# A change to a kernel

A Trainium2 kernel in raw Bass. Each change is traced through the code before it is run; then its result is given, and at the end why.

## The kernel

This version passes the check below. Parts that the changes do not touch are left out, as marked.

~~~python
from contextlib import ExitStack
import numpy as np
import concourse.bass as bass
from concourse import mybir
ALU = mybir.AluOpType
ACT = mybir.ActivationFunctionType
AX = mybir.AxisListType
F32 = mybir.dt.float32
F32R = mybir.dt.float32r
BF16 = mybir.dt.bfloat16
I32 = mybir.dt.int32
U32 = mybir.dt.uint32
P = 128
EPS = 1e-5
HEADS = 8
DH = 64
SCALE = 1.0 / (DH ** 0.5 * float(np.log(20)))
def spread_blocks(sp, blocks, rows, landed):
    for a in range(4):
        sp.dma_start(blocks[a * 32:(a + 1) * 32], rows[:, bass.ts(a, P)]).then_inc(landed, 16)
def turn_blocks(nc, turned, blocks):
    return nc.vector.transpose(turned.rearrange("p c (i q) -> p q c i", q=4),
                               blocks.rearrange("p q (i c) -> p q c i", c=turned.shape[1]))
def part_sum(part):
    return 32 if part == 2 else 16
def load_part(sp, weights, part, w, landed):
    f = weights["f"][part]
    if part < 2:
        sp.dma_start(f[:, :, :], w.rearrange("(p c) h -> p c h", p=P)).then_inc(landed, 16)
        return
    m = f.shape[1] - 1
    H = w.shape[0]
    sp.dma_start(f[:, 0:m, :], w[0:m * P].rearrange("(m p) n -> p m n", p=P)).then_inc(landed, 16)
    sp.dma_start(f[0:H - m * P, m, :], w[m * P:H]).then_inc(landed, 16)
def split_high(nc, weights, part, p, made):
    f, hi = weights["f"][part], weights["hi"][p][part]
    if part < 2:
        nc.scalar.activation(hi[:, :, :], f[:, :, :], ACT.Copy).then_inc(made, 1)
        return
    m, r = f.shape[1] - 1, weights["last_rows"]
    nc.scalar.activation(hi[:, 0:m, :], f[:, 0:m, :], ACT.Copy).then_inc(made, 1)
    nc.scalar.activation(hi[0:r, m, :], f[0:r, m, :], ACT.Copy).then_inc(made, 1)
def split_low(nc, weights, part, p, made):
    f, hi, lo = weights["f"][part], weights["hi"][p][part], weights["lo"][p][part]
    if part < 2:
        nc.vector.tensor_tensor(lo[:, :, :], f[:, :, :], hi[:, :, :].bitcast(F32), ALU.subtract).then_inc(made, 1)
        return
    m, r = f.shape[1] - 1, weights["last_rows"]
    nc.vector.tensor_tensor(lo[:, 0:m, :], f[:, 0:m, :], hi[:, 0:m, :].bitcast(F32), ALU.subtract).then_inc(made, 1)
    nc.vector.tensor_tensor(lo[0:r, m, :], f[0:r, m, :], hi[0:r, m, :].bitcast(F32), ALU.subtract).then_inc(made, 1)
def attention_block(nc, ctx, dims, dram, keep):
    B, C, L = dims["B"], dims["C"], dims["L"]
    NH = B * HEADS
    NT = B * C // P
    KC = L // P
    def sb(name, shape, dt=F32):
        return ctx.enter_context(nc.sbuf_tensor(name, shape, dt))
    def sem(name):
        return ctx.enter_context(nc.semaphore(name))
# ... lines 60 to 62 left out
    E, H = dims["E"], dims["H"]
# ... lines 64 to 99 left out
    ps_max = ctx.enter_context(nc.psum_tensor("ps_max", [P, 2, L], F32))
    ps_s = ctx.enter_context(nc.psum_tensor("ps_s", [P, KC, L], F32))
    ps_o = [ctx.enter_context(nc.psum_tensor(f"ps_o{p}", [P, L], F32)) for p in range(2)]
# ... lines 103 to 161 left out
    def within(i, p, ahead=0):
        return not isinstance(i, int) or 0 <= 2 * i + p + ahead < NH
    block = ctx.enter_context(nc.Block("attention"))
    @block.sync
    def _(sp):
        def load(i, b):
            for p in range(2):
                if not isinstance(i, int) or i >= 1:
                    heads = 2 * i + (p - 1)
                    if not isinstance(i, int):
# ... lines 172 to 178 left out
                for half in head_rows:
                    sp.dma_start(kd[p][half, :], c_rows[2 * i + p]).then_inc(k_landed[p], 16)
            if not isinstance(i, int) or i >= 2:
                pairs = i - 1 if isinstance(i, int) else sp.snap(i - 1)
                sp.wait_ge(v_made, pairs)
# ... lines 184 to 186 left out
        def store(t, b, rows):
# ... lines 188 to 191 left out
            if not isinstance(t, int):
                sp.sem_inc(sp_passed, 1)
            if not isinstance(t, int) or t >= 2:
                sp.wait_ge(blocks_turned, turned)
            if not isinstance(t, int):
                sp.sem_inc(sp_passed, 1)
            spread_blocks(sp, x_blocks[b], x_hat[rows], blocks_landed if rows < 2 else last_landed)
            sp.dma_start(xn_rows[bass.ts(t, P), :], x_hat[rows][:, :]).then_inc(xhat_stored, 16)
        def load_x1(tiles):
            rows = dram["x"].rearrange("b (t p) l -> p (b t) l", p=P)
            sp.dma_start(x1[:, tiles, :], rows[:, tiles]).then_inc(x1_landed, 16)
# ... lines 203 to 227 left out
    def _(pool):
# ... lines 229 to 234 left out
        def inverse_sigma(made, count, mean_var, out):
            nc.gpsimd.tensor_scalar(var_e[:, :], mean_var[:, 1:2], EPS, None, ALU.add).then_inc(rstd_step, 1)
            pool.wait_ge(rstd_step, count * 2 + 1)
            nc.gpsimd.tensor_tensor(out[:, 0:1], var_e[:, :], minus_half[:, :], ALU.pow).then_inc(rstd_step, 1)
            pool.wait_ge(rstd_step, count * 2 + 2)
            pool.sem_inc(pool_passed, 1)
            nc.gpsimd.tensor_scalar(out[:, 1:2], mean_var[:, 0:1], out[:, 0:1], -1.0, ALU.mult,
                                    ALU.mult).then_inc(made, 1)
# ... lines 243 to 261 left out
        def add_attention(i):
            pool.wait_ge(attn_made, i + 1)
            nc.gpsimd.tensor_tensor(x1[:, i, :], x1[:, i, :], attn[:, :], ALU.add).then_inc(x1_made, 1)
            pool.wait_ge(x1_made, i + 1)
            pool.sem_inc(pool_passed, 1)
        def tile_sigma(t, calls):
            if not isinstance(t, int) or t >= 1:
                pool.wait_ge(xhat_made, t)
            pool.wait_ge(stats2_made, t + 1)
            pool.sem_inc(pool_passed, 1)
            inverse_sigma(rstd2_made, calls, mv2, rstd2)
        for n in range(3):
            queries(n // 2, n % 2, n)
        def pair(i, calls):
            later = within(i, 0, 3)
            if later:
                queries(i + 1, 1, calls)
            if isinstance(i, int) and i == 1:
                pool.wait_ge(x1_landed, 32)
            if not isinstance(i, int) or i >= 1:
                add_attention(i - 1)
            if within(i, 0, 4):
                queries(i + 2, 0, calls + 1)
            if not isinstance(i, int) or i >= 1:
                tile_sigma(i - 1, calls + 2 if within(i, 0, 4) else calls + 1 if later else calls)
        pair(0, 3)
# ... lines 288 to 296 left out
    def _(act):
        def highs(i, p):
            act.wait_ge(k_landed[p], 32 * (i + 1))
            if not isinstance(i, int) or i >= 1:
                act.wait_ge(s_ready, 2 * (2 * i + p - 1))
            nc.scalar.activation(k_hl[p][:, :], kd[p][:, :], ACT.Copy).then_inc(khi_made, 1)
            act.wait_ge(rstd_made, 2 * i + p + 1)
            act.wait_ge(x_landed[p], 32 * (i + 1))
            nc.scalar.activation(q_hi[p][:, :], xd[p][:, :], ACT.Identity, scale=rstd[p][:, 0:1],
                                 bias=rstd[p][:, 1:2]).then_inc(qhi_made, 1)
            nc.scalar.activation(k_h1[p][0:DH, :], kd[p][0:DH, :], ACT.Copy).then_inc(kh1_made, 1)
        def max_row(i, p):
            act.wait_ge(row_ready, 2 * i + p + 1)
            nc.scalar.activation(q_lo[p][DH:DH + 1, :], ps_max[DH:DH + 1, 0, :], ACT.Copy).then_inc(row_made, 1)
        def exponents(i, p):
            if not isinstance(i, int) or i >= 1:
                act.wait_ge(pv_done, 2 * i + p - 1)
            for half in range(2):
                c = slice(half * KC // 2, (half + 1) * KC // 2)
                act.wait_ge(s_ready, 2 * (2 * i + p) + half + 1)
                act.sem_inc(act_passed, 1)
                nc.scalar.activation(probs[p][:, c, :], ps_s[:, c, :], ACT.Exp,
                                     scale=s_pair[:, bass.ts(i, 1)]).then_inc(exp_done, 1)
        def numerators(i, p):
            act.wait_ge(pv_done, 2 * i + p + 1)
            if not isinstance(i, int) or i >= 1:
                act.wait_ge(attn_made, i)
            rows = head_rows[p]
            nc.scalar.activation(numer[rows, :], ps_o[p][rows, :], ACT.Copy).then_inc(numer_made, 1)
        def tile_norm(t, b):
            act.wait_ge(rstd2_made, t + 1)
            if not isinstance(t, int) or t >= 1 and b < 2:
                act.wait_ge(xhat_stored, 16 * t)
                act.wait_ge(blocks_landed, 64 * t)
            nc.scalar.activation(x_hat[b][:, :], x1[:, bass.ts(t, 1), :].rearrange("p o l -> p (o l)"), ACT.Identity,
                                 scale=rstd2[:, 0:1], bias=rstd2[:, 1:2]).then_inc(xhat_made, 1)
        def tile_copy(t):
            act.wait_ge(blocks_turned, t + 1)
            nc.scalar.activation(xt[:, :, bass.ts(t, P)], x_turned[:, :, :], ACT.Copy).then_inc(xt_made, 1)
        def step(i, p, b):
            if within(i, p, -1):
                numerators(*((i - 1, 1) if p == 0 else (i, 0)))
            if within(i, p, 1):
                exponents(*((i, 1) if p == 0 else (i + 1, 0)))
            if within(i, p, 3):
                highs(*((i + 1, 1) if p == 0 else (i + 2, 0)))
            if within(i, p, 2):
                max_row(i + 1, p)
            if p == 0 and within(i, p, -4):
                tile_norm(i - 2, b)
            if p and within(i, p, -7):
                tile_copy(i - 3)
        def weights_high(part):
            act.wait_ge(w_landed[part], part_sum(part))
            split_high(nc, weights, part, 0, whi_made)
# ... lines 352 to 357 left out
        nc.scalar.activation(gate_t[:, :, :], ps_o[1][:, 0:KC * E].rearrange("p (c e) -> p c e", c=KC),
                             ACT.Copy).then_inc(gate_made, 1)
        max_row(0, 0)
        act.wait_ge(scale_made, 1)
# ... lines 362 to 380 left out
        def logits(q):
            act.wait_ge(logits_ready, q + 1)
            nc.scalar.activation(logits_t[:, bass.ts(q, L)], ps_max[0:E, q % 2, :], ACT.Copy).then_inc(logits_made, 1)
        logits(0)
        tile_copy(NT - 3)
# ... lines 386 to 391 left out
    def _(dve):
# ... lines 393 to 408 left out
        def head_stats(i, p):
            dve.wait_ge(x_landed[p], 32 * (i + 1))
            nc.vector.bn_stats(stats[p][:, :], xd[p][:, :]).then_inc(stats_raw, 1)
            if not isinstance(i, int) or i >= 1:
                dve.wait_ge(rstd_made, 2 * i + p - 1)
            dve.wait_ge(stats_raw, 2 * i + p + 1)
            dve.sem_inc(dve_passed, 1)
            nc.vector.bn_aggr(mv[p][:, :], stats[p][:, :]).then_inc(stats_made, 1)
        def values(i, b, turns):
            dve.wait_ge(rows_landed[b], 64 * (turns + 1))
            if not isinstance(i, int) or i >= 2:
                dve.wait_ge(pv_done, 2 * i - 2)
            for p in range(2):
                last = nc.vector.transpose(v_t[b][:, :, 2 * p, :].rearrange("p c (g j) -> p g c j", g=2),
                                           k_rows[b][:, 2 * p:2 * p + 2, :].rearrange("p g (j c) -> p g c j", c=KC))
            last.then_inc(v_made, 1)
        def take_max(i, p, half):
            dve.wait_ge(max_ready, 2 * (2 * i + p) + half + 1)
            nc.vector.tensor_reduce(qmax[p][:, 2 * half:2 * half + 2], ps_max[:, :, :], AX.X,
                                    ALU.max).then_inc(max_taken, 1)
        def spread_max(i, p):
            dve.wait_ge(max_taken, 2 * (2 * i + p) + 2)
            if not isinstance(i, int) or i >= 1 or p:
                dve.wait_ge(row_ready, 2 * i + p)
            nc.vector.tensor_tensor(diag[:, :, :], neg_ident[:, :].unsqueeze(1).to_broadcast([P, KC, P]),
                                    qmax[p][:, :].unsqueeze(2).to_broadcast([P, KC, P]),
                                    ALU.mult).then_inc(diag_made, 1)
        def turn_sums(i, p):
            dve.wait_ge(pv_done, 2 * i + p + 1)
            if not isinstance(i, int) or i >= 1:
                dve.wait_ge(recip_made, 2 * i - 1)
            nc.vector.transpose(sums_t[head_rows[p], :], ps_o[p][head_rows[1 - p], :]).then_inc(sums_turned, 1)
        def normalize(i):
            dve.wait_ge(sums_turned, 2 * i + 2)
            nc.vector.reciprocal(recip_col[:, :],
                                 sums_t[:, :].rearrange("p (b c) -> p b c", c=32)[:, :, 0]).then_inc(recip_made, 1)
            dve.wait_ge(recip_made, 2 * i + 1)
            nc.vector.transpose(recip[:, :],
                                recip_col[:, :].unsqueeze(2).to_broadcast([P, L // 32, 32])).then_inc(recip_made, 1)
            dve.wait_ge(recip_made, 2 * i + 2)
            dve.wait_ge(numer_made, 2 * i + 2)
            if not isinstance(i, int) or i >= 1:
                dve.wait_ge(x1_made, i)
            nc.vector.tensor_tensor(attn[:, :], numer[:, :], recip[:, :], ALU.mult).then_inc(attn_made, 1)
        def tile_stats(t):
            dve.wait_ge(x1_made, t + 1)
            if not isinstance(t, int) or t >= 1:
                dve.wait_ge(rstd2_made, t)
            nc.vector.bn_stats(stats2[:, :], x1[:, t, :]).then_inc(stats2_raw, 1)
            dve.wait_ge(stats2_raw, t + 1)
            dve.sem_inc(dve_passed, 1)
            nc.vector.bn_aggr(mv2[:, :], stats2[:, :]).then_inc(stats2_made, 1)
        def tile_turn(t, b):
            if isinstance(t, int) and t == NT - 1:
                dve.wait_ge(last_landed, 64)
            else:
                dve.wait_ge(blocks_landed, 64 * (t + 1))
            if not isinstance(t, int) or t >= 1:
                dve.wait_ge(xt_made, t)
            turn_blocks(nc, x_turned[:, :, :], x_blocks[b]).then_inc(blocks_turned, 1)
# ... lines 469 to 484 left out
        def step(i, p, b, turns):
            if within(i, p, -1):
                turn_sums(*((i - 1, 1) if p == 0 else (i, 0)))
            if within(i, p, 2):
                take_max(i + 1, p, 0)
            if within(i, p, 3):
                head_stats(*((i + 1, 1) if p == 0 else (i + 2, 0)))
            if within(i, p, 2):
                take_max(i + 1, p, 1)
                spread_max(i + 1, p)
            if p == 0 and within(i, p, -1):
                normalize(i - 1)
            if p and within(i, p, -2):
                tile_stats(i - 1)
            if p and within(i, p, -7):
                tile_turn(i - 3, 1 - b)
            if p and within(i, p, 1):
                values(i + 1, 1 - b, turns + b)
        for i in range(4):
# ... lines 504 to 509 left out
        def weights_low(part):
            dve.wait_ge(whi_made, part + 1)
            split_low(nc, weights, part, 0, wlo_made)
# ... lines 513 to 519 left out
        weights_low(1)
        tile_turn(NT - 3, 1)
        tile_stats(NT - 1)
        tile_turn(NT - 2, 0)
        dve.wait_ge(whi_made, 4)
        weights_low(2)
        tile_turn(NT - 1, 1)
    @block.tensor
    def _(pe):
        def max_scores(i, p, half):
            pe.wait_ge(klo_made, 2 * i + p + 1)
            pe.wait_ge(qhi_made, 2 * i + p + 1)
            if half or p or not isinstance(i, int) or i >= 1:
                pe.wait_ge(max_taken, 2 * (2 * i + p) + half)
            if half == 0 and (p or not isinstance(i, int) or i >= 1):
                pe.wait_ge(row_made, 2 * i + p)
            for j in range(2):
                last = nc.tensor.matmul(ps_max[:, j, :], q_hi[p][:, bass.ts(2 * half + j, P)], k_hl[p][:, :],
                                        start=True, stop=True)
            last.then_inc(max_ready, 1)
        def spread_row(i, p):
            pe.wait_ge(diag_made, 2 * i + p + 1)
            nc.tensor.matmul(ps_max[:, 0, :], ones_r[:, :], diag[:, :, :], start=True,
                             stop=True).then_inc(row_ready, 1)
        def chunk_keys(k, c, rows):
            return k[0:rows, c:L:KC]
        def scores_high(i, p):
            if p or not isinstance(i, int) or i >= 1:
                pe.wait_ge(exp_done, 2 * (2 * i + p))
            for c in range(KC):
                nc.tensor.matmul(ps_s[:, c, :], chunk_keys(k_hl[p], c, P), q_hi[p][:, :], start=True, stop=False)
        def scores_low(i, p):
            pe.wait_ge(row_made, 2 * i + p + 1)
            pe.wait_ge(kh1_made, 2 * i + p + 1)
            pe.wait_ge(qlo_made, 2 * i + p + 1)
            for c in range(KC):
                last = nc.tensor.matmul(ps_s[:, c, :], chunk_keys(k_h1[p], c, 96), q_lo[p][0:96, :],
                                        start=False, stop=True)
                if c % 2:
                    last.then_inc(s_ready, 1)
        def weigh_values(i, p, b, chunks):
            for c in chunks:
                if c == 0:
                    pe.wait_ge(v_made, i + 1)
                    if not isinstance(i, int) or i >= 1:
                        pe.wait_ge(numer_made, 2 * i + p - 1)
                        pe.wait_ge(sums_turned, 2 * i + p - 1)
                    elif p:
                        pe.wait_ge(gate_made, 1)
                if c % 2 == 0:
                    pe.wait_ge(exp_done, 2 * (2 * i + p) + c // 2 + 1)
                last = nc.tensor.matmul(ps_o[p][:, :], v_t[b][:, c, p:p + 2, :], probs[p][:, c, :], start=c == 0,
                                        stop=c == KC - 1)
            if KC - 1 in chunks:
                last.then_inc(pv_done, 1)
        def step(i, p, b, turns):
            following = (i, 1) if p == 0 else (i + 1, 0)
            if within(i, p, 1):
                scores_high(*following)
            if within(i, p, 2):
                max_scores(i + 1, p, 0)
            if within(i, p, 1):
                scores_low(*following)
            weigh_values(i, p, b, [0])
            if within(i, p, 2):
                max_scores(i + 1, p, 1)
            weigh_values(i, p, b, [1, 2, 3])
            if within(i, p, 2):
                spread_row(i + 1, p)
        pe.wait_ge(ident_made, 1)
        pe.wait_ge(consts_made, 7)
        max_scores(0, 0, 0)
        pe.wait_ge(gate_landed, 16)
        for c in range(KC):
            last = nc.tensor.transpose(ps_o[1][:, c * E:(c + 1) * E], gate_sb[:, c:L:KC], ident[0:E, 0:E])
        last.then_inc(gate_turned, 1)
        max_scores(0, 0, 1)
        spread_row(0, 0)
        scores_high(0, 0)
        max_scores(0, 1, 0)
        scores_low(0, 0)
        max_scores(0, 1, 1)
        spread_row(0, 1)
        for i in range(4):
            step(i, 0, i % 2, i // 2)
            step(i, 1, i % 2, i // 2)
        with pe.Fori(0, (NT - 6) // 2) as k:
            for b in range(2):
                step(k * 2 + (4 + b), 0, b, k + 2)
                step(k * 2 + (4 + b), 1, b, k + 2)
        for i in range(NT - 2, NT):
            step(i, 0, i % 2, i // 2)
            step(i, 1, i % 2, i // 2)
        pe.wait_ge(row_made, NH)
        for q in range(dims["early_logits"]):
            pe.wait_ge(xt_made, (q + 1) * (L // P))
            if q >= 2:
                pe.wait_ge(logits_made, q - 1)
            for c in range(KC):
                last = nc.tensor.matmul(ps_max[0:E, q % 2, :], gate_t[:, c, :], xt[:, c, bass.ts(q, L)], start=c == 0,
                                        stop=c == KC - 1)
            last.then_inc(logits_ready, 1)
def experts_block(nc, ctx, dims, dram, keep):
    T, L, E, H = dims["T"], dims["L"], dims["E"], dims["H"]
    NT = T // P
    GROUP = 2 * P
    NS = T // GROUP
    NX = 2 * T // GROUP + E - 1
    KC = L // P
    MH = -(-H // P)
    HR = [min(P, H - m * P) for m in range(MH)]
    assert NS == 8 and NX % 2 == 1 and KC == 4 and MH == 3 and E == 8
    def sb(name, shape, dt=F32):
        return ctx.enter_context(nc.sbuf_tensor(name, shape, dt))
    def ps(name, shape, dt=F32):
        return ctx.enter_context(nc.psum_tensor(name, shape, dt))
    def sem(name):
        return ctx.enter_context(nc.semaphore(name))
    x1, xt, ident, ones_f = keep["x1"], keep["xt"], keep["ident"], keep["ones_f"]
    gate_t, logits_t, x_rows, weights = keep["gate_t"], keep["logits_t"], keep["x_rows"], keep["weights"]
    for half in ("hi", "lo"):
        weights[half].append([sb(f"w{n}_{half}1", [P, c, f], F32R)
                              for n, c, f in ((1, KC, H), (3, KC, H), (2, MH, L))])
    w_hi, w_lo = weights["hi"], weights["lo"]
    x_hi = [sb(f"x_hi{b}", [P, KC, GROUP], F32R) for b in range(2)]
    x_lo = [sb(f"x_lo{b}", [P, KC, GROUP], F32R) for b in range(2)]
    silu = sb("silu", [P, MH, GROUP])
    g_f = sb("g_f", [P, MH, GROUP])
    g_hi = sb("g_hi", [P, MH, GROUP], F32R)
    g_lo = sb("g_lo", [P, MH, GROUP], F32R)
    y_sb = [sb(f"y_sb{j}", [P, L]) for j in range(2)]
    x_blocks = [xt[:, b, 0:2 * L].rearrange("p (j q f) -> p j q f", j=2, q=4) for b in range(2)]
    x_turned = [xt[:, 2 + b, 0:KC * GROUP].rearrange("p (c t) -> p c t", c=KC) for b in range(2)]
    slots_in = [sb(f"slots_in{p}", [P, 2, 2], U32) for p in range(2)]
    slots_out = [sb(f"slots_out{p}", [P, 2, 2], U32) for p in range(2)]
    e_neg = sb("e_neg", [P, NT, E])
    score = sb("score", [P, NT, E])
    top = sb("top", [P, NT, 8])
    top_i = sb("top_i", [P, NT, 8], U32)
    top_f = sb("top_f", [P, NT, 2])
    iota_e = sb("iota_e", [P, E])
    chosen = [sb(f"chosen{j}", [P, NT, E]) for j in range(2)]
    either = sb("either", [P, NT, E], BF16)
    top_sum = sb("top_sum", [P, NT])
    top_inv = sb("top_inv", [P, NT])
    upper = sb("upper", [P, P], BF16)
    ones_b = sb("ones_b", [P, P], BF16)
    running = sb("running", [P, E, NT])
    before = sb("before", [P, E])
    count = sb("count", [P, E])
    need = sb("need", [P, E])
    need_up = sb("need_up", [P, E])
    ends = sb("ends", [P, E])
    starts = sb("starts", [P, E])
    place_a = sb("place_a", [P, E, NT])
    picked = sb("picked", [P, NT, E])
    dest_f = sb("dest_f", [P, 2, NT])
    dest = sb("dest", [P, 2, NT], U32)
    entry = sb("entry", [P, NT, 2, 2], U32)
    iota_g = sb("iota_g", [1, NX + 1])
    past = sb("past", [1, NX + 1, E])
    group_f = sb("group_f", [1, NX + 1])
    group_e = sb("group_e", [1, NX + 1], I32)
    table = sb("table", [P, 2 * NX, 2], U32)
    ps_h = [ps(f"ps_h{m}", [P, 2, GROUP]) for m in range(MH)]
    ps_y = [ps(f"ps_y{j}", [P, L]) for j in range(2)]
    ps_r = ps("ps_r", [P, 4, P])
    names = """logits_ready logits_made logits_turned exp_made score_step
        top_made entry_iota iota_made either_made ranks_ready route_step dest_made group_made consts_set upper_zero
        upper_made table_preset table_filled table_landed xhi_made xlo_made hu_ready silu_made gf_made ghi_made
        glo_made y_ready y_taken out_stored upper_hi_made upper_lo_made lower_hi_made lower_lo_made ins_made outs_made
        turned add_done w1_landed w3_landed w2_landed entry_made gather_passed sp_passed""".split()
    S = {n: sem(n) for n in names}
    x_landed = [sem(f"rows_landed{p}") for p in range(2)]
    blocks_landed = [sem(f"blocks_landed{p}") for p in range(2)]
    w_landed = [S["w1_landed"], S["w3_landed"], S["w2_landed"]]
    out, xn, slot_table = dram["out"], dram["xn"], dram["slots"]
    block = ctx.enter_context(nc.Block("experts"))
    LAST = NS + NX - 1
    def at_least(v, bound):
        return not isinstance(v, int) or v >= bound
    def at_most(v, bound):
        return not isinstance(v, int) or v <= bound
    def run(eng, step, between=None):
        for G in range(2):
            step(G, G)
            if between is not None and G == 0:
                between()
        with eng.Fori(1, (NS - 2) // 2) as k:
            for b in range(2):
                step(k * 2 + b, b)
        for G in range(NS - 2, NS + 2):
            step(G, G % 2, G - NS, (G - NS) // 2)
        with eng.Fori(1, (NX - 3) // 2) as k:
            for b in range(2):
                step(k * 2 + (NS + b), b, k * 2 + b, k)
        for G in range(LAST - 2, LAST + 1):
            step(G, G % 2, G - NS, (G - NS) // 2)
    @block.sync
    def _(sp):
        def load(k, w, parts):
            for part in parts:
                if k is not None and at_least(k, 2):
                    if part < 2:
                        sp.wait_ge(S["upper_lo_made"], 2 * k - 3 + part)
                    else:
                        sp.wait_ge(S["lower_lo_made"], 2 * k - 2)
                load_part(sp, weights, part, w[part], w_landed[part])
        def load_group(s, parts):
            e = sp.value_load(group_e[0:1, bass.ds(s, 1)], min_val=0, max_val=E - 1)
            load(s + 1, [dram["w1"][e], dram["w3"][e], dram["w2"][e]], parts)
        def store(t):
            sp.wait_ge(S["y_taken"], t + 1)
            sp.dma_start(out[bass.ts(t, P), :], x1[:, t, :]).then_inc(S["out_stored"], 16)
        def spread(s, h, p):
            sp.wait_ge(x_landed[p], 32 * (h + 1))
            if at_least(s, 2):
                sp.wait_ge(S["turned"], 2 * (s - 1))
            else:
                sp.wait_ge(S["xlo_made"], 2 * NS)
            if not isinstance(s, int):
                sp.sem_inc(S["sp_passed"], 1)
            for j in range(2):
                spread_blocks(sp, x_blocks[p][:, j], x_rows[:, 2 * p + j, :], blocks_landed[p])
        with sp.Fori(0, NS - 2) as t:
            store(t)
        sp.wait_ge(S["group_made"], 1)
        load_group(0, (0, 1, 2))
        for t in range(NS - 2, 2 * NS - 4):
            store(t)
        spread(0, 0, 0)
        spread(1, 0, 1)
        load_group(1, (0, 1))
        for t in range(2 * NS - 4, 2 * NS - 2):
            store(t)
        load_group(2, (0, 1))
        spread(2, 1, 0)
        for t in range(2 * NS - 2, 2 * NS):
            store(t)
        load_group(1, (2,))
        with sp.Fori(0, (NX - 3) // 2) as k:
            for u in range(2):
                s = k * 2 + (3 + u)
                load_group(s, (0, 1))
                spread(s, k + (1 + u), 1 - u)
                load_group(k * 2 + (2 + u), (2,))
        load_group(NX - 1, (2,))
    @block.gpsimd
    def _(pool):
        nc.gpsimd.memset(upper[:, :], 1.0).then_inc(S["upper_zero"], 1)
        pool.wait_ge(S["upper_zero"], 1)
        nc.gpsimd.affine_select(out=upper[:, :], in_=upper[:, :], compare_op=ALU.is_gt, fill=0.0, base=0,
                                pattern=[[1, P]], channel_multiplier=-1).then_inc(S["upper_made"], 1)
        nc.gpsimd.iota(iota_e[:, :], [[1, E]], base=0, channel_multiplier=0,
                       allow_small_or_imprecise_dtypes=True).then_inc(S["iota_made"], 1)
        nc.gpsimd.iota(iota_g[:, :], [[1, NX + 1]], base=0, channel_multiplier=0,
                       allow_small_or_imprecise_dtypes=True).then_inc(S["iota_made"], 1)
        nc.gpsimd.iota(entry[:, :, :, 0], [[P, NT], [0, 2]], base=0, channel_multiplier=1).then_inc(S["entry_iota"], 1)
        nc.gpsimd.iota(table[:, :, 0], [[0, 2 * NX]], base=T, channel_multiplier=1).then_inc(S["entry_iota"], 1)
        nc.gpsimd.iota(table[:, :, 1], [[0, 2 * NX]], base=0, channel_multiplier=0).then_inc(S["entry_iota"], 1)
        pool.wait_ge(S["entry_iota"], 3)
        table_dram = slot_table.rearrange("(g p) w -> p g w", p=P)
        pool.dma_start(table_dram, table[:, :, :]).then_inc(S["table_preset"], 16)
        pool.wait_ge(S["table_preset"], 16)
        pool.wait_ge(S["dest_made"], 1)
        pool.wait_ge(S["entry_made"], 1)
        for i in range(NT):
            for j in range(2):
                nc.gpsimd.indirect_dma_start(
                    slot_table, bass.IndirectOffsetOnAxis(ap=dest[:, j, i:i + 1], axis=0), entry[:, i, j, :],
                    None).then_inc(S["table_filled"], 16)
        pool.wait_ge(S["table_filled"], 16 * 2 * NT)
        pool.dma_start(table[:, :, :], table_dram).then_inc(S["table_landed"], 16)
        pool.wait_ge(S["table_landed"], 16)
        def slots_for(s, slots, made):
            if not isinstance(s, int):
                pool.sem_inc(S["gather_passed"], 1)
            nc.gpsimd.tensor_copy(slots[:, :, :], table[:, bass.ts(s, 2), :]).then_inc(made, 1)
        def fetch(s, h, p):
            if at_least(s, 2):
                pool.wait_ge(blocks_landed[p], 128 * h)
            slots_for(s, slots_in[p], S["ins_made"])
            pool.wait_ge(S["ins_made"], s + 1)
            pool.sem_inc(S["gather_passed"], 1)
            for j in range(2):
                nc.gpsimd.indirect_dma_start(
                    x_rows[:, 2 * p + j, :], None, xn,
                    bass.IndirectOffsetOnAxis(ap=slots_in[p][:, j, 0:1], axis=0)).then_inc(x_landed[p], 16)
        def add(s, p):
            for j in range(2):
                pool.wait_ge(S["y_taken"], 2 * (NS + s) + j + 1)
                if j or at_least(s, 1):
                    pool.wait_ge(S["add_done"], 16 * (2 * s + j))
                pool.sem_inc(S["gather_passed"], 1)
                nc.gpsimd.indirect_dma_start(
                    out, bass.IndirectOffsetOnAxis(ap=slots_out[p][:, j, 0:1], axis=0), y_sb[j][:, :], None,
                    compute_op=ALU.add).then_inc(S["add_done"], 16)
        def step(s, p, h):
            add(s, p)
            if at_most(s, NX - 5):
                fetch(s + 4, h + 2, p)
            if at_most(s, NX - 3):
                pool.wait_ge(S["add_done"], 32 * (s + 1))
                slots_for(s + 2, slots_out[p], S["outs_made"])
        for s in range(2):
            fetch(s, 0, s)
            slots_for(s, slots_out[s], S["outs_made"])
        for s in range(2):
            fetch(s + 2, 1, s)
        pool.wait_ge(S["out_stored"], 16 * 2 * NS)
        for s in range(2):
            step(s, s, 0)
        with pool.Fori(1, (NX - 5) // 2) as k:
            for p in range(2):
                step(k * 2 + p, p, k)
        for s in range(NX - 5, NX):
            step(s, s % 2, s // 2)
        pool.wait_ge(S["add_done"], 32 * NX)
    @block.scalar
    def _(act):
        def split_x(G, b, j, s=None):
            if at_least(G, 2):
                act.wait_ge(S["hu_ready"], 3 * (G - 1))
            if s is None:
                source = xt[:, :, bass.ds(G * GROUP + j * P, P)]
            else:
                act.wait_ge(S["turned"], 2 * s + j + 1)
                source = x_turned[b][:, :, bass.ts(j, P)]
            nc.scalar.activation(x_hi[b][:, :, bass.ts(j, P)], source, ACT.Copy).then_inc(S["xhi_made"], 1)
        def gate(G, m):
            act.wait_ge(S["hu_ready"], 3 * G + m + 1)
            if at_least(G, 1):
                act.wait_ge(S["gf_made"], 3 * G + m - 2)
            nc.scalar.activation(silu[0:HR[m], m, :], ps_h[m][0:HR[m], 0, :], ACT.Silu).then_inc(S["silu_made"], 1)
        def weight_y(G, s, p):
            for j in range(2):
                act.wait_ge(S["y_ready"], 2 * G + j + 1)
                act.wait_ge(S["outs_made"], s + 1)
                if at_least(s, 1):
                    act.wait_ge(S["add_done"], 16 * (2 * s - 1 + j))
                nc.scalar.activation(y_sb[j][:, :], ps_y[j][:, :], ACT.Copy,
                                     scale=slots_out[p][:, j, 1:2].bitcast(F32)).then_inc(S["y_taken"], 1)
        def upper_high(k, p, part):
            act.wait_ge(S["hu_ready"], 3 * (k + (NS - 2)))
            act.wait_ge(w_landed[part], 16 * k)
            split_high(nc, weights, part, p, S["upper_hi_made"])
        def lower_high(k, p):
            act.wait_ge(S["y_ready"], 2 * (k + (NS - 2)))
            act.wait_ge(w_landed[2], 32 * k)
            split_high(nc, weights, 2, p, S["lower_hi_made"])
        for G in range(2):
            for j in range(2):
                split_x(G, G, j)
        for n, q in enumerate(range(dims["early_logits"], T // L)):
            act.wait_ge(S["logits_ready"], n + 1)
            nc.scalar.activation(logits_t[:, bass.ts(q, L)], ps_y[n % 2][0:E, :], ACT.Copy).then_inc(S["logits_made"], 1)
        act.wait_ge(S["logits_turned"], 1)
        nc.scalar.activation(e_neg[:, :, :], ps_r[:, 0, :].rearrange("p (i e) -> p i e", e=E), ACT.Exp,
                             scale=-1.0).then_inc(S["exp_made"], 1)
        for m in range(MH):
            gate(0, m)
        def step(G, b, s=None, h=None):
            routed_2 = s is not None and at_least(s, -2) and at_most(s, NX - 3)
            if routed_2:
                upper_high(s + 3, 1 - b, 0)
                upper_high(s + 3, 1 - b, 1)
            if at_most(G, LAST - 1):
                gate(G + 1, 0)
            if s is not None and at_least(s, 0):
                weight_y(G, s, b)
            if s is None:
                for j in range(2):
                    split_x(G + 2, b, j)
            elif routed_2:
                for j in range(2):
                    split_x(G + 2, b, j, s + 2)
            if s is not None and at_least(s, -1) and at_most(s, NX - 2):
                lower_high(s + 2, b)
            if at_most(G, LAST - 1):
                gate(G + 1, 1)
                gate(G + 1, 2)
        run(act, step)
    @block.vector
    def _(dve):
        def split_x(G, b, j, s=None):
            dve.wait_ge(S["xhi_made"], 2 * G + j + 1)
            source = xt[:, :, bass.ds(G * GROUP + j * P, P)] if s is None else x_turned[b][:, :, bass.ts(j, P)]
            nc.vector.tensor_tensor(x_lo[b][:, :, bass.ts(j, P)], source, x_hi[b][:, :, bass.ts(j, P)].bitcast(F32),
                                    ALU.subtract).then_inc(S["xlo_made"], 1)
        def turn(s, h, p):
            dve.wait_ge(blocks_landed[p], 128 * (h + 1))
            for j in range(2):
                turn_blocks(nc, x_turned[p][:, :, bass.ts(j, P)], x_blocks[p][:, j]).then_inc(S["turned"], 1)
        def hidden(G, m):
            r = HR[m]
            dve.wait_ge(S["silu_made"], 3 * G + m + 1)
            nc.vector.tensor_tensor(g_f[0:r, m, :], silu[0:r, m, :], ps_h[m][0:r, 1, :],
                                    ALU.mult).then_inc(S["gf_made"], 1)
            dve.wait_ge(S["gf_made"], 3 * G + m + 1)
            if at_least(G, 1):
                dve.wait_ge(S["y_ready"], 2 * G)
            nc.vector.tensor_copy(g_hi[0:r, m, :], g_f[0:r, m, :]).then_inc(S["ghi_made"], 1)
            dve.wait_ge(S["ghi_made"], 3 * G + m + 1)
            nc.vector.tensor_tensor(g_lo[0:r, m, :], g_f[0:r, m, :], g_hi[0:r, m, :].bitcast(F32),
                                    ALU.subtract).then_inc(S["glo_made"], 1)
        def add_x1(G):
            for j in range(2):
                dve.wait_ge(S["y_ready"], 2 * G + j + 1)
                t = G * 2 + j
                nc.vector.tensor_tensor(x1[:, t, :], ps_y[j][:, :], x1[:, t, :], ALU.add).then_inc(S["y_taken"], 1)
        def upper_low(k, p, part):
            dve.wait_ge(S["upper_hi_made"], 2 * k - 1 + part)
            split_low(nc, weights, part, p, S["upper_lo_made"])
        def lower_low(k, p):
            dve.wait_ge(S["lower_hi_made"], 2 * k)
            split_low(nc, weights, 2, p, S["lower_lo_made"])
        def scores():
            dve.wait_ge(S["exp_made"], 1)
            nc.vector.tensor_scalar(e_neg[:, :, :], e_neg[:, :, :], 1.0, None, ALU.add).then_inc(S["score_step"], 1)
            dve.wait_ge(S["score_step"], 1)
            nc.vector.reciprocal(score[:, :, :], e_neg[:, :, :]).then_inc(S["score_step"], 1)
            dve.wait_ge(S["score_step"], 2)
            for i in range(NT):
                nc.vector.max(top[:, i, :], score[:, i, :]).then_inc(S["top_made"], 1)
            for i in range(NT):
                dve.wait_ge(S["top_made"], i + 1)
                last = nc.vector.max_index(top_i[:, i, :], top[:, i, :], score[:, i, :])
            last.then_inc(S["score_step"], 1)
            dve.wait_ge(S["score_step"], 3)
            nc.vector.tensor_copy(top_f[:, :, :], top_i[:, :, 0:2]).then_inc(S["score_step"], 1)
            dve.wait_ge(S["score_step"], 4)
            dve.wait_ge(S["iota_made"], 2)
            for j in range(2):
                nc.vector.tensor_tensor(chosen[j][:, :, :], iota_e[:, :].unsqueeze(1).to_broadcast([P, NT, E]),
                                        top_f[:, :, j:j + 1].to_broadcast([P, NT, E]),
                                        ALU.is_equal).then_inc(S["score_step"], 1)
            dve.wait_ge(S["score_step"], 6)
            nc.vector.tensor_tensor(either[:, :, :], chosen[0][:, :, :], chosen[1][:, :, :],
                                    ALU.add).then_inc(S["either_made"], 1)
            nc.vector.tensor_tensor(top_sum[:, :], top[:, :, 0], top[:, :, 1], ALU.add).then_inc(S["score_step"], 1)
            dve.wait_ge(S["score_step"], 7)
            nc.vector.tensor_scalar(top_sum[:, :], top_sum[:, :], 1e-20, None, ALU.add).then_inc(S["score_step"], 1)
            dve.wait_ge(S["score_step"], 8)
            nc.vector.reciprocal(top_inv[:, :], top_sum[:, :]).then_inc(S["score_step"], 1)
            dve.wait_ge(S["score_step"], 9)
            for j in range(2):
                nc.vector.scalar_tensor_tensor(entry[:, :, j, 1].bitcast(F32), top[:, :, j], dims["routed_scale"],
                                               top_inv[:, :], ALU.mult, ALU.mult).then_inc(S["score_step"], 1)
            dve.wait_ge(S["score_step"], 11)
            dve.wait_ge(S["entry_iota"], 3)
            dve.sem_inc(S["entry_made"], 1)
        def places():
            ranks = ps_r[:, 1, :].rearrange("p (e i) -> p e i", e=E)
            totals = ps_r[:, 2, :]
            steps = [0]
            def routed(ins):
                steps[0] += 1
                ins.then_inc(S["route_step"], 1)
                dve.wait_ge(S["route_step"], steps[0])
            dve.wait_ge(S["ranks_ready"], 1)
            routed(nc.vector.tensor_tensor_scan(running[:, :, :].rearrange("p e i -> p (e i)"), ones_f[:, 0:E * NT], totals,
                                                0.0, ALU.mult, ALU.add))
            routed(nc.vector.memset(before[:, 0:1], 0.0))
            routed(nc.vector.tensor_copy(before[:, 1:E], running[:, 0:E - 1, NT - 1]))
            routed(nc.vector.tensor_tensor(count[:, :], running[:, :, NT - 1], before[:, :], ALU.subtract))
            routed(nc.vector.tensor_scalar(need[:, :], count[:, :], 1.0 / GROUP, 0.5 - 0.5 / GROUP, ALU.mult, ALU.add))
            routed(nc.vector.tensor_scalar(need_up[:, :], need[:, :], 8388608.0, None, ALU.add))
            routed(nc.vector.tensor_scalar(need[:, :], need_up[:, :], -8388608.0, None, ALU.add))
            routed(nc.vector.tensor_tensor_scan(ends[:, :], ones_f[:, 0:E], need[:, :], 0.0, ALU.mult, ALU.add))
            routed(nc.vector.tensor_tensor(past[:, :, :], ends[0:1, :].unsqueeze(1).to_broadcast([1, NX + 1, E]),
                                           iota_g[:, :].unsqueeze(2).to_broadcast([1, NX + 1, E]), ALU.is_le))
# ... lines 991 to 1005 left out
        def step(G, b, s=None, h=None):
            routed_2 = s is not None and at_least(s, -2) and at_most(s, NX - 3)
            if routed_2:
                upper_low(s + 3, 1 - b, 0)
                upper_low(s + 3, 1 - b, 1)
            if routed_2:
                turn(s + 2, h + 1, b)
            if s is None or not at_least(s, 0):
                add_x1(G)
            if at_most(G, LAST - 1):
                hidden(G + 1, 0)
            if s is None:
                for j in range(2):
                    split_x(G + 2, b, j)
            elif routed_2:
                for j in range(2):
                    split_x(G + 2, b, j, s + 2)
            if s is not None and at_least(s, -1) and at_most(s, NX - 2):
                lower_low(s + 2, b)
            if at_most(G, LAST - 1):
                hidden(G + 1, 1)
                hidden(G + 1, 2)
# ... lines 1028 to 1036 left out
    def _(pe):
        def up(G, b, tiles, k, p):
# ... lines 1039 to 1041 left out
            for m in tiles:
                cols = slice(m * P, m * P + HR[m])
                if at_least(G, 1):
                    pe.wait_ge(S["gf_made"], 3 * G + m - 2)
                for part in range(2):
# ... lines 1047 to 1053 left out
        def down(G, k, p):
# ... lines 1055 to 1057 left out
            for j in range(2):
                if at_least(G, 1):
                    pe.wait_ge(S["y_taken"], 2 * G + j - 1)
                for m in range(MH):
                    pe.wait_ge(S["glo_made"], 3 * G + m + 1)
                    r, tokens = HR[m], bass.ts(j, P)
                    nc.tensor.matmul(ps_y[j][:, :], g_hi[0:r, m, tokens], hi[0:r, m, :], start=m == 0, stop=False)
                    nc.tensor.matmul(ps_y[j][:, :], g_hi[0:r, m, tokens], lo[0:r, m, :], start=False, stop=False)
                    last = nc.tensor.matmul(ps_y[j][:, :], g_lo[0:r, m, tokens], hi[0:r, m, :], start=False,
                                            stop=m == MH - 1)
                last.then_inc(S["y_ready"], 1)
        late = T // L - dims["early_logits"]
        for n, q in enumerate(range(dims["early_logits"], T // L)):
            for c in range(KC):
                last = nc.tensor.matmul(ps_y[n % 2][0:E, :], gate_t[:, c, :], xt[:, c, bass.ts(q, L)], start=c == 0,
                                        stop=c == KC - 1)
            last.then_inc(S["logits_ready"], 1)
        pe.wait_ge(S["logits_made"], late)
        for i in range(NT):
            last = nc.tensor.transpose(ps_r[:, 0, i * E:(i + 1) * E], logits_t[:, bass.ts(i, P)], ident[0:E, 0:E])
        last.then_inc(S["logits_turned"], 1)
        up(0, 0, range(MH), None, 0)
        def count_ranks():
            pe.wait_ge(S["either_made"], 1)
            pe.wait_ge(S["upper_made"], 1)
            pe.wait_ge(S["consts_set"], 1)
            by_expert = either[:, :, :].rearrange("p i e -> p e i")
            nc.tensor.matmul(ps_r[:, 1, :], upper[:, :], by_expert, start=True, stop=True)
            nc.tensor.matmul(ps_r[:, 2, :], ones_b[:, :], by_expert, start=True, stop=True).then_inc(S["ranks_ready"], 1)
        def step(G, b, s=None, h=None):
            routed, routed_1 = s is not None and at_least(s, 0), s is not None and at_least(s, -1)
            set_1 = (s + 2, b) if routed_1 else (None, 0)
            if at_most(G, LAST - 1):
                up(G + 1, 1 - b, [0], *set_1)
            if isinstance(G, int) and G == 0:
                count_ranks()
            down(G, *((s + 1, 1 - b) if routed else (None, 0)))
            if at_most(G, LAST - 1):
                up(G + 1, 1 - b, [1, 2], *set_1)
        run(pe, step)
def build(nc, ins, out):
    x = ins["x"]
    B, C, L = x.shape
    E, _, H = ins["L0_ffn_w1"].shape
    T = B * C
    NT = T // P
    NX = 2 * T // (2 * P) + E - 1
    dims = {"B": B, "C": C, "L": L, "T": T, "E": E, "H": H, "routed_scale": 2.5, "early_logits": 3}
    dram = {
# ... lines 1107 to 1109 left out
        "xn": nc.dram_tensor("xn", (T + P, L), F32, kind="Internal").ap(),
        "slots": nc.dram_tensor("slots", (NX * 2 * P, 2), U32, kind="Internal").ap(),
    }
    with ExitStack() as common:
        def sb(name, shape, dt=F32):
            return common.enter_context(nc.sbuf_tensor(name, shape, dt))
# ... lines 1116 to 1120 left out
        KC, MH = L // P, -(-H // P)
# ... lines 1122 to 1128 left out
_INS = ['x', 'ctx_2048', 'itok_B_779_1933', 'L0_ffn_gate_w', 'L0_ffn_w1', 'L0_ffn_w2', 'L0_ffn_w3', 'L0_ffn_sw1',
        'L0_ffn_sw2', 'L0_ffn_sw3']
def kernel(**inputs):
# ... lines 1132 to 1135 left out
    for name in _INS:
        a = np.ascontiguousarray(inputs[name])
        arrays[f"in_{name}_dram"] = a
        aps[name] = nc.dram_tensor(f"in_{name}_dram", a.shape, mybir.dt.from_np(a.dtype), kind="ExternalInput").ap()
    shape = inputs["x"].shape
    rows = shape[0] * shape[1]
    out = nc.dram_tensor("out_0_dram", (rows + P, shape[2]), F32, kind="ExternalOutput").ap()
# ... lines 1143 to 1146 left out
~~~

## The check

Each version is built for the chip and then run in the instruction-level simulator with its race detector on. The run must end, and the outputs must be finite and agree with the reference within bounds. A version can fail by a data race, a semaphore race, a deadlock, NaN or inf, wrong values, a read of memory that it has not written, or a refusal by the build. The simulator fills memory that was never written with NaN and refuses most reads of bytes that still belong to an earlier tile.

## Change 1, to the kernel above

~~~diff
--- before.py
+++ after.py
@@ -647,7 +647,7 @@
     g_f = sb("g_f", [P, MH, GROUP])
     g_hi = sb("g_hi", [P, MH, GROUP], F32R)
     g_lo = sb("g_lo", [P, MH, GROUP], F32R)
-    y_sb = [sb(f"y_sb{j}", [P, L]) for j in range(2)]
+    y_sb = [[sb(f"y_sb{p}{j}", [P, L]) for j in range(2)] for p in range(2)]
     x_blocks = [xt[:, b, 0:2 * L].rearrange("p (j q f) -> p j q f", j=2, q=4) for b in range(2)]
     x_turned = [xt[:, 2 + b, 0:KC * GROUP].rearrange("p (c t) -> p c t", c=KC) for b in range(2)]
     slots_in = [sb(f"slots_in{p}", [P, 2, 2], U32) for p in range(2)]
@@ -812,7 +812,7 @@
                     pool.wait_ge(S["add_done"], 16 * (2 * s + j))
                 pool.sem_inc(S["gather_passed"], 1)
                 nc.gpsimd.indirect_dma_start(
-                    out, bass.IndirectOffsetOnAxis(ap=slots_out[p][:, j, 0:1], axis=0), y_sb[j][:, :], None,
+                    out, bass.IndirectOffsetOnAxis(ap=slots_out[p][:, j, 0:1], axis=0), y_sb[p][j][:, :], None,
                     compute_op=ALU.add).then_inc(S["add_done"], 16)
         def step(s, p, h):
             add(s, p)
@@ -855,9 +855,9 @@
             for j in range(2):
                 act.wait_ge(S["y_ready"], 2 * G + j + 1)
                 act.wait_ge(S["outs_made"], s + 1)
-                if at_least(s, 1):
-                    act.wait_ge(S["add_done"], 16 * (2 * s - 1 + j))
-                nc.scalar.activation(y_sb[j][:, :], ps_y[j][:, :], ACT.Copy,
+                if at_least(s, 2):
+                    act.wait_ge(S["add_done"], 16 * (2 * s - 3 + j))
+                nc.scalar.activation(y_sb[p][j][:, :], ps_y[j][:, :], ACT.Copy,
                                      scale=slots_out[p][:, j, 1:2].bitcast(F32)).then_inc(S["y_taken"], 1)
         def upper_high(k, p, part):
             act.wait_ge(S["hu_ready"], 3 * (k + (NS - 2)))
~~~

### Trace

1. Hunks, in order.
   - Hunk 1 turns `y_sb` from two `[P, L]` F32 tensors into four, indexed `[p][j]`.
   - Hunk 2 makes the source of the accumulating DMA in `add` `y_sb[p][j]`.
   - Hunk 3 changes ACT's guard in `weight_y` from s >= 1 and `16 * (2 * s - 1 + j)` to s >= 2 and `16 * (2 * s - 3 + j)`. It also writes `y_sb[p][j]`.

2. Shapes. `KC == 4` gives L = 512. `NS == 8` with GROUP = 256 gives T = 2048 and NT = 16. NX = 4096/256 + 7 = 23. Hunk 1 adds 2 * 512 * 4 = 4096 bytes per partition. The names `y_sb00` to `y_sb11` are distinct.

3. Do writer and reader choose the same p? ACT calls `weight_y(G, s, b)`.
   - The static tails use b = G % 2 and s = G - 8, so b = s % 2.
   - In the loop, `step(k * 2 + (NS + b), b, k * 2 + b, k)` gives s = 2k + b and parity b.
   - Pool uses `step(s, s, 0)` for s = 0, 1, then `step(k * 2 + p, p, k)`, then `step(s, s % 2, s // 2)`.
   - At s = 0, 9 and 22 both sides use 0, 1 and 0, so the names agree.

4. Is each buffer written before the DMA reads it? `add` waits `pool.wait_ge(S["y_taken"], 2 * (NS + s) + j + 1)`. The first 16 increments come from DVE's `add_x1`, and ACT's (s, j) is number 16 + 2s + j + 1. At s = 0, j = 0 the wait is 17, which ACT's write of `y_sb[0][0]` supplies. DVE's sixteenth increment precedes it, because PE's `down` for G = 8 waits on `y_taken` 15 (j = 0) and 16 (j = 1). Could ACT's j = 0 increment stand in for DVE's sixteenth? PE reaches 15 for j = 0 while DVE's second may be pending, but PE also waits on the `glo_made` of group 8, which DVE issues through `hidden(G + 1, ...)` after `add_x1(7)`. DVE's queue is strict FIFO, so the count is ordered.

5. Is the overwrite safe? `y_sb[p][j]` was last read by add (s-2, j), number 2(s-2)+j+1 = 2s-3+j. For s = 2 the wait is 16 and 32; for s = 10, 272 and 288; for s = 22, 656 and 672. Those are exactly the completions needed. At s = 0 and 1 the buffers are new.

6. Can increments from different DMAs meet that wait early? The Trainium skill's page on DMA warns that two in-flight DMAs sharing one semaphore can mix counts. `pool.wait_ge(S["add_done"], 16 * (2 * s + j))` stands before each add except the first, so one add is in flight at a time. A multiple of 16 therefore means all earlier adds have landed.

7. Did the weaker wait protect anything else? `slots_out[p]` is refilled only after `pool.wait_ge(S["add_done"], 32 * (s + 1))`. ACT's `outs_made >= s + 1` then implies both adds of s-2 are complete. That also bounds ACT's lead, and no cycle appears: the new wait is weaker than the old one. `ps_y` reuse is still held by `y_taken`, unchanged. The accumulations into `out` remain serial.

8. Space is the remaining question. Weight bytes per set are 4 * (8H + 1536). Sets are f, two hi and two lo, so five: 160H + 30720.
   - `x1` and `xt` are 32768 each, inferred from their indices.
   - `x_hi`/`x_lo` 16384; `silu`, `g_f`, `g_hi`, `g_lo` 12288; old `y_sb` 4096.
   - `x_rows` 8192 and, if it is a buffer of its own, `logits_t` 8192 (inferred); `gate_t`, `ident`, `ones_f` about 1152.
   - The printed small tensors, from `slots_in` to `table`, about 7856.
   - Sum: 154416 + 160H before the change, 158512 + 160H after.

9. The Trainium skill's SBUF page gives 224 - 16, about 208 KiB usable. By this sum the old kernel fits for H up to about 365; the new one fits only for H up to about 340. `MH == 3` allows 257 to 384. The value of H is not printed, and the lines of the common allocations are left out. A SwiGLU width of two thirds of 512, H = 341, would by this sum need 213072 bytes, just over before any padding. H = 320 would leave about 3,100 free. The reuse of `xt` for `x_blocks` and `x_turned` points to a tight budget.

10. Weighing. Ordering, parity and counts close: the riskiest access, ACT's overwrite of `y_sb[p][j]`, is closed by `16 * (2 * s - 3 + j)`. The 4 KiB growth lands close to the limit and overflows for the upper part of the possible widths. The forecast leans to a build refusal for space, with a pass nearly as likely because H is not printed.

Verdict before the run: the build refuses it (chance of passing: 45 in 100).

### Result

The version passed the check. It also gave the right result on a Trainium2 chip.

## Why change 1 passed

A near version failed with a data race:

~~~text
RaceCondition: Single-core race (core 0)
READ(out_0_dram) without proper synchronization with prior op WRITE(out_0_dram) that updates add_done to 144, but this READ only waited on add_done >= 128. Both are SDMA packets (numbered per (queue, engine) ring, over the whole run, in the order their producers registered them): prior is packet #58 on SWDGE queue 0 (qPoolDynamic) engine 8; current is packet #59 on SWDGE queue 0 (qPoolDynamic) engine 8: same ring (engine 8), but no packet from #58 up to (not including) #59 carries DMB, and a bit on the later packet itself orders nothing before it. Remedy: DMB on the earlier packet (or one betw [cut]
[cut]
~~~

From that version to this one:

~~~diff
--- before.py
+++ after.py
@@ -809,6 +809,6 @@
             for j in range(2):
                 pool.wait_ge(S["y_taken"], 2 * (NS + s) + j + 1)
-                if j == 0 and at_least(s, 1):
-                    pool.wait_ge(S["add_done"], 32 * s)
+                if j or at_least(s, 1):
+                    pool.wait_ge(S["add_done"], 16 * (2 * s + j))
                 pool.sem_inc(S["gather_passed"], 1)
                 nc.gpsimd.indirect_dma_start(
@@ -857,5 +857,5 @@
                 act.wait_ge(S["outs_made"], s + 1)
                 if at_least(s, 2):
-                    act.wait_ge(S["add_done"], 32 * (s - 1))
+                    act.wait_ge(S["add_done"], 16 * (2 * s - 3 + j))
                 nc.scalar.activation(y_sb[p][j][:, :], ps_y[j][:, :], ACT.Copy,
                                      scale=slots_out[p][:, j, 1:2].bitcast(F32)).then_inc(S["y_taken"], 1)
~~~

The riskiest place is the accumulate into `out`. Every add reads rows of `out` and writes them back, and a second add in flight can touch the same row. In this version `pool.wait_ge(S["add_done"], 16 * (2 * s + j))` stands before every add except the first, so add number 2s+j+1 is issued only after the 2s+j earlier ones have landed.

The near version waited only at j == 0, for `32 * s`. Its message fits s = 4: the j = 0 add takes `add_done` to 144, and the j = 1 add reads `out_0_dram` having waited only for 128. The message adds that the same ring did not order the two packets. The DMA page of the Trainium skill gives the same rule: an accumulate beside another access to the same bytes must wait for the earlier DMA's semaphore.

The doubled `y_sb` holds too. ACT's wait `16 * (2 * s - 3 + j)` is 16 times the number of the add that last read `y_sb[p][j]`. Because adds run one at a time, a multiple of 16 cannot be made up from two DMAs in flight. The near version's ACT wait, `32 * (s - 1)`, was at least as strong, so that line likely played no part in its race.

The trace in hindsight. Steps 9 and 10 went wrong; the arithmetic of step 8 is right for the buffers it lists, but several of their sizes are inferred, and `logits_t` is a view of `x_rows`, so its 8192 bytes should not have been counted. Step 9 took "H = 341" from a guess about a width ratio, and step 10 turned a total that could not be formed into a forecast of refusal. The sum rests on inferred buffers and an unprinted H, so the printed code showed only that growth is 4096 bytes per partition; the build accepted it. The reuse of `xt` was read as evidence of a full memory without any check.

Step 4 is loose about why ACT's first increment cannot stand in for DVE's sixteenth. PE's `down(G, ...)` for G = 8 itself waits at j = 0 for `y_taken` 15 and at j = 1 for 16. ACT's j = 0 copy could come before DVE's sixteenth on that evidence alone; the `glo_made` wait closes it, since `hidden(8, ...)` follows `add_x1(7)` in DVE's program, as the step goes on to say.

Steps 5 and 6 counted the waits correctly and named the line that keeps the adds apart.

To carry over. When a source buffer of accumulating DMAs is doubled, check that each add still waits for the one before it on the shared destination, and that the weakened buffer wait names the exact add that last read that slot.
